# A change to a kernel

A Trainium2 kernel in raw Bass. Each change is traced through the code before it is run; then its result is given, and at the end why.

## The inputs

From the reference program:

~~~python
kernel_name = 'mk_prb_d1_jaxref_r8_880fde'
_drawn_inputs = setup_inputs
def setup_inputs(seed: int=0):
    np.random.seed(seed)
    _w = jnp.asarray
    def _L0_attn_setup():
        import jax, jax.numpy as jnp
        import numpy as np
        N_HEADS = 16
        D_HEAD = 128
        D_MODEL = 256
        MAXLEN = 256
        key = jax.random.key(seed)
        ks = jax.random.split(key, 9)
        b, t = (2, 256)
        hd = N_HEADS * D_HEAD
        init = 0.02
        return {'x': jax.random.normal(ks[0], (b, t, D_MODEL), dtype=jnp.float32), 'Wq': jax.random.normal(ks[1], (D_MODEL, hd), dtype=jnp.float32) * init, 'bq': jnp.zeros((hd,), dtype=jnp.float32), 'Wk': jax.random.normal(ks[2], (D_MODEL, hd), dtype=jnp.float32) * init, 'bk': jnp.zeros((hd,), dtype=jnp.float32), 'Wv': jax.random.normal(ks[3], (D_MODEL, hd), dtype=jnp.float32) * init, 'bv': jnp.zeros((hd,), dtype=jnp.float32), 'Wo': jax.random.normal(ks[4], (hd, D_MODEL), dtype=jnp.float32) * init, 'bo': jnp.zeros((D_MODEL,), dtype=jnp.float32)}
    _L0_attn_in = _L0_attn_setup()
    def _L0_ffn_setup():
        import jax, jax.numpy as jnp
        import numpy as np
        TOPK = 6
        CAP = 128
        ROUTE_SCALE = 1.0
        key = jax.random.key(seed)
        k = jax.random.split(key, 6)
        B, T, C = (2, 256, 256)
        E, H, HS = (64, 32, 64)
        std = 0.01
        return {'x': jax.random.normal(k[0], (B, T, C), jnp.float32), 'w_gate': jax.random.normal(k[1], (C, E), jnp.float32) * std, 'w_shared_up': jax.random.normal(k[2], (C, 2 * HS), jnp.float32) * std, 'w_shared_down': jax.random.normal(k[3], (HS, C), jnp.float32) * std, 'w_up': jax.random.normal(k[4], (E, C, 2 * H), jnp.float32) * std, 'w_down': jax.random.normal(k[5], (E, H, C), jnp.float32) * std}
    _L0_ffn_in = _L0_ffn_setup()
    _d = {'L0_attn_x': _L0_attn_in['x'], 'L0_attn_Wq': _L0_attn_in['Wq'], 'L0_attn_bq': _L0_attn_in['bq'], 'L0_attn_Wk': _L0_attn_in['Wk'], 'L0_attn_bk': _L0_attn_in['bk'], 'L0_attn_Wv': _L0_attn_in['Wv'], 'L0_attn_bv': _L0_attn_in['bv'], 'L0_attn_Wo': _L0_attn_in['Wo'], 'L0_attn_bo': _L0_attn_in['bo'], 'L0_ffn_w_gate': _L0_ffn_in['w_gate'], 'L0_ffn_w_shared_up': _L0_ffn_in['w_shared_up'], 'L0_ffn_w_shared_down': _L0_ffn_in['w_shared_down'], 'L0_ffn_w_up': _L0_ffn_in['w_up'], 'L0_ffn_w_down': _L0_ffn_in['w_down']}
    _x0 = _d['L0_attn_x']
    _d['L0_attn_x'] = jax.random.normal(jax.random.fold_in(jax.random.key(seed), 1), (4, 1024, 256), dtype=_x0.dtype)
    del _x0
    return _d
def setup_inputs(seed=0):
    import zlib
    import numpy as np
    out = dict(_drawn_inputs(seed))
    spreads = {'L0_attn_bq': (0.0, 0.8),
     'L0_attn_bk': (0.0, 0.8),
     'L0_attn_bv': (0.0, 0.1),
     'L0_attn_bo': (0.0, 0.1)}
    factors = {'L0_attn_Wq': 8.0,
     'L0_attn_Wk': 8.0,
     'L0_ffn_w_gate': 8.0,
     'L0_ffn_w_shared_up': 8.0,
     'L0_ffn_w_shared_down': 8.0,
     'L0_ffn_w_up': 8.0,
     'L0_ffn_w_down': 8.0}
    for name, (base, spread) in spreads.items():
        noise = np.random.default_rng([zlib.crc32(name.encode()), seed]).standard_normal(out[name].shape)
        drawn = base * np.exp(spread * noise) if base else spread * noise
        out[name] = jnp.asarray(drawn.astype(out[name].dtype))
    for name, factor in factors.items():
        out[name] = (out[name] * factor).astype(out[name].dtype)
    return out
~~~

## The kernel

This version passes the check below. Parts that the changes do not touch are left out, as marked.

~~~python
from contextlib import ExitStack
import concourse.bass as bass
from concourse import mybir
F32 = mybir.dt.float32
BF16 = mybir.dt.bfloat16
F16 = mybir.dt.float16
RMAX = bass.bass_isa.ReduceOp.max
U32 = mybir.dt.uint32
ALU = mybir.AluOpType
ACT = mybir.ActivationFunctionType
AX = mybir.AxisListType
P = 128
TOPK = 6
CAP = 128
EPS = 1e-5
MASKED = -3.0e38
LOGIT_LOW, LOGIT_HIGH = -104.0, 16.7
XN_BOUND = 16.0
TOP = 15
O_SHIFT = 2.0 ** -10
def causal_attention_with_moe(nc, x, Wq, bq, Wk, bk, Wv, bv, Wo, bo, w_gate, w_sup, w_sdown, w_up, w_down, out):
    B, T, C = x.shape
    HD = Wq.shape[1]
    D = 128
    H = HD // D
    SCALE = float(D) ** -0.5
    KC = C // P
    NT = B * T // P
    TB = T // P
    TPH = T // H
    E = w_gate.shape[1]
    HE = w_down.shape[1]
    HS = w_sdown.shape[0]
    G4 = 4
    NG = NT // G4
    EG = 4
    SLOTS = E * CAP
    assert C == 256 and T == 1024 and H == 16 and E == 64 and EG * HE == P and H * D == HD
    xn_d = nc.dram_tensor("xn_rows", (NT * P, C), F32, kind="Internal").ap()
    xnT_d = nc.dram_tensor("xn_columns", (P, 2, KC, NT * P), F16, kind="Internal").ap()
    routed_d = nc.dram_tensor("routed", (P, NT, C), F32, kind="Internal").ap()
    disp_d = nc.dram_tensor("dispatched", (SLOTS, C), F32, kind="Internal").ap()
    eout_d = nc.dram_tensor("expert_out", (SLOTS + P, C), F32, kind="Internal").ap()
    x_v = x.rearrange("b (t p) c -> p (b t) c", p=P)
    out_v = out.rearrange("b (t p) c -> p (b t) c", p=P)
    with ExitStack() as ctx:
        def sb(name, shape, dt=F32):
            return ctx.enter_context(nc.sbuf_tensor(name, shape, dt))
        def sem(name):
            return ctx.enter_context(nc.semaphore(name))
# ... lines 51 to 53 left out
        ident = sb("ident", [P, P])
# ... lines 55 to 76 left out
        ps_s = ctx.enter_context(nc.psum_tensor("ps_s", [P, 2, 2 * 512], F32))
        ps_t = ctx.enter_context(nc.psum_tensor("ps_t", [P, 2, 512], F32))
        ps_o = ctx.enter_context(nc.psum_tensor("ps_o", [P, 512], F32))
        ps_y = ctx.enter_context(nc.psum_tensor("ps_y", [P, 512], F32))
# ... lines 81 to 123 left out
        max_step = sem("max_step")
        max_ready = sem("max_ready")
        p_ready = sem("p_ready")
        t_done = sem("t_done")
        t_high = sem("t_high")
        t_ready = sem("t_ready")
        o_done = sem("o_done")
        o_high = sem("o_high")
        o_ready = sem("o_ready")
# ... lines 133 to 163 left out
        eo_stored = sem("eo_stored")
# ... lines 165 to 172 left out
        def psb(name, shape, dt=F32):
            return pro.enter_context(nc.sbuf_tensor(name, shape, dt))
# ... lines 175 to 222 left out
        vh = sb("vh", [P, 2, 2, TB * D], F16)
# ... lines 224 to 227 left out
        yscale = sb("yscale", [P, TB])
        tmp = ExitStack()
        prob = tmp.enter_context(nc.sbuf_tensor("prob", [P, 2, T], F32))
        probT = tmp.enter_context(nc.sbuf_tensor("probT", [P, 2, 2, T], F16))
        oT = tmp.enter_context(nc.sbuf_tensor("oT", [P, 2, 2, P], F16))
        oF = tmp.enter_context(nc.sbuf_tensor("oF", [P, 2, P], F32))
        tmp.close()
# ... lines 235 to 241 left out
        eo = sb("eo", [P, 2, EG, C])
        W_IN = 16 * 8
        WSTEPS = 8 + 9 + 7
        T_RING = [("T", 0, 0), ("T", 1, 0), ("T", 2, 0), ("V", 0, 0), ("T", 3, 0), ("V", 1, 0)]
        T_RING += [("T", j, c) for j in range(4, TB) for c in range(2)]
        V_RING = [n for n, (what, _, _) in enumerate(T_RING) if what == "V"]
        RING = len(T_RING)
        def ring_count(i, n, project=True):
            left_out = 0 if project else sum(what == "V" for what, _, _ in T_RING[:n])
            return RING * i + n - left_out + 3
        def bank_count(i, n, project=True):
            m = n - 2
            while not project and m >= 0 and T_RING[m][0] == "V":
                m -= 2
            return RING * i + n + 1 if m < 0 else ring_count(i, m, project)
        S_SLOT = [0, 1, 0, 0, 0, 1, 0, 1]
        block = ctx.enter_context(nc.Block())
        views = [Wq.rearrange("(k p) n -> p k n", p=P), Wk.rearrange("(k p) n -> p k n", p=P),
                 Wv.rearrange("(k p) n -> p k n", p=P), Wo.rearrange("(h d) c -> d h c", d=D)]
        @block.sync
        def _(sp):
            sp.dma_start(resid[:, 0:NT // 2, :], x_v[:, 0:NT // 2, :]).then_inc(x_in, 16)
            sp.dma_start(resid[:, NT // 2:, :], x_v[:, NT // 2:, :]).then_inc(x_in, 16)
            sp.dma_start(w_gs[:, :, 0:E], w_gate.rearrange("(k p) n -> p k n", p=P)).then_inc(w_in, 16)
            sp.dma_start(w_gs[:, :, E:], w_sup.rearrange("(k p) n -> p k n", p=P)).then_inc(w_in, 16)
            for n in range(2):
                sp.dma_start(stg[n].rearrange("p (k n) -> p k n", k=KC), views[n]).then_inc(wload[n], 16)
            for n in range(2):
                sp.dma_start(w_sd[n * HS:(n + 1) * HS, :], w_sdown).then_inc(w_in, 16)
            sp.dma_start(bqT[:], bq.rearrange("(m d) -> d m", d=D)).then_inc(w_in, 16)
            sp.dma_start(bkT[:], bk.rearrange("(m d) -> d m", d=D)).then_inc(w_in, 16)
            sp.dma_start(bvT[:], bv.rearrange("(m d) -> d m", d=D)).then_inc(w_in, 16)
            sp.dma_start(cvec[:], bo.partition_broadcast(P)).then_inc(w_in, 16)
            with sp.Fori(0, NG) as g:
                sp.wait_ge(xn_ready, G4 * g + G4)
                sp.dma_start(xn_d.rearrange("(t p) c -> p t c", p=P)[:, bass.ds(g * G4, G4), :], xn[:]).then_inc(xn_stored, 16)
                sp.wait_ge(xn_low, KC * g + KC)
                for n in range(2):
                    sp.dma_start(xnT_d[:, n, :, bass.ds(g * (G4 * P), G4 * P)], xnth[:, n, :, :]).then_inc(xt_stored, 16)
            sp.wait_ge(const_ready, 1)
            zv = disp_d.rearrange("(n p r) c -> n p (r c)", p=P, r=4)
            for n in range(SLOTS // (4 * P)):
                sp.dma_start(zv[n], zeros[:]).then_inc(zero_stored, 16)
            sp.dma_start(eout_d[SLOTS:SLOTS + P, :], zeros[:, 0:C]).then_inc(zero_stored, 16)
            sp.wait_ge(xt_stored, 32 * NG)
            def load_xT(b):
                if b:
                    sp.wait_ge(t_done, ring_count(H * b - 2, V_RING[1]))
                for n in range(2):
                    sp.dma_start(xT[:, n, :, :], xnT_d[:, n, :, b * T:(b + 1) * T]).then_inc(xT_in, 16)
            sp.wait_ge(route_ready, 2)
            load_xT(0)
            load_xT(1)
            sp.wait_ge(scattered, 16 * TOPK * NT)
            sp.wait_ge(y_added, TB * H + 1)
            rows_v = disp_d.rearrange("(g e p) c -> p g e c", e=EG, p=P)
            up_v = w_up.rearrange("e (k p) n -> p e k n", p=P)
            down_v = w_down.rearrange("(g e) h c -> (e h) g c", e=EG)
            def load_experts(g, first):
                for u in range(2):
                    if not first:
                        sp.wait_ge(et_done, 2 * g + u - 1)
                    sp.dma_start(ex[:, u, :, :], rows_v[:, bass.ds(2 * g + u, 1), :, :].rearrange("p a e c -> p (a e) c")).then_inc(ex_in[u], 16)
                for u in range(2):
                    if not first:
                        sp.wait_ge(eu_done, 2 * g + u - 1)
                    for e in range(EG):
                        sp.dma_start(eup[:, u, e, :, :], up_v[:, bass.ds((2 * g + u) * EG + e, 1), :, :].rearrange("p a k n -> p (a k) n")).then_inc(eup_in[u], 16)
                for u in range(2):
                    if not first:
                        sp.wait_ge(ed_done, 2 * g + u - 1)
                    sp.dma_start(edn[:, u, :], down_v[:, bass.ds(2 * g + u, 1), :].rearrange("p a c -> p (a c)")).then_inc(edn_in[u], 16)
            load_experts(0, True)
            with sp.Fori(1, E // EG // 2) as g:
                load_experts(g, False)
            for b in range(2, B):
                load_xT(b)
        @block.gpsimd
        def _(pool):
            pool.memset(zeros[:], 0.0).then_inc(const_ready, 1)
            pool.memset(ident[:], 0.0).then_inc(fill_ready, 1)
            pool.memset(identb[:], 0.0).then_inc(fill_ready, 1)
            pool.memset(causal[:], 0.0).then_inc(fill_ready, 1)
# ... lines 325 to 418 left out
        def _(pe):
# ... lines 420 to 424 left out
            NGS = E + 2 * HS
# ... lines 426 to 440 left out
            def group(g, before, after):
                pe.wait_ge(xt_ready, KC * g + KC)
                if before:
                    pe.wait_ge(hs_ready, g)
                for t in range(G4):
                    for k in range(KC):
                        mm = pe.matmul(g_ps[t // 2][:, (t % 2) * NGS:(t % 2 + 1) * NGS], xnt[:, k, t * P:(t + 1) * P],
                                       w_gs[:, k, :], start=(k == 0), stop=(k == KC - 1))
                mm.then_inc(g_done, 1)
                if before:
                    shared_down(g - 1, before == 1)
                if after:
                    transpose_x(g + 1)
                pe.wait_ge(hs_ready, g + 1)
                for n in range(2):
                    mm = pe.transpose(ps_t[:, 0, n * P:(n + 1) * P], sh[:, 2 * n:2 * n + 2, :].rearrange("p t h -> p (t h)"), ident[:])
                mm.then_inc(ht_done, 1)
# ... lines 458 to 480 left out
            PASSES = ((0, 0), (0, 1), (1, 0))
            def project_q(i, s, h):
                for m in range(H):
                    if m % (H // 2) == 0:
                        pe.wait_ge(k_ready, 2 * i + 2 * m // H + 1)
                    for n, (a, c) in enumerate(PASSES):
                        for k in range(KC):
                            mm = pe.matmul(ps_s[:, 1, m * TPH:(m + 1) * TPH], wq[:, a, k, m * D:(m + 1) * D],
                                           xT[:, c, k, bass.ds(h * TPH, TPH)], start=(n + k == 0), stop=(n + k == 3))
                    if m % (H // 2) == H // 2 - 1:
                        mm.then_inc(q_done, 1)
# ... lines 492 to 498 left out
            def project_v(h, half, bank):
                for r in range(4):
                    tok = (4 * half + r) * P
                    for n, (a, c) in enumerate(PASSES):
                        for k in range(KC):
                            mm = pe.matmul(ps_t[:, bank, r * D:(r + 1) * D], xT[:, a, k, tok:tok + P],
                                           wv[:, c, k, bass.ds(h * D, D)], start=(n + k == 0), stop=(n + k == 3))
                mm.then_inc(t_done, 1)
            def scores(u, j):
                w = (j + 1) * P
                slot = S_SLOT[j]
                for lo in range(0, w, 512):
                    hi = min(w, lo + 512)
                    for n, (a, c) in enumerate(PASSES):
                        mm = pe.matmul(ps_s[:, slot, lo:hi], qT[:, u, a, j * P:(j + 1) * P], kT[:, u, c, lo:hi],
                                       start=(n == 0), stop=(n == 2 and hi < w))
                pe.matmul(ps_s[:, slot, j * P:w], identb[:], causal[:], start=False, stop=True).then_inc(s_done, 1)
            def transposes(i, j, project):
                pe.wait_ge(p_ready, TB * i + j + 1)
                for n, (what, jj, c) in enumerate(T_RING):
                    if what != "T" or jj != j:
                        continue
                    pe.wait_ge(t_ready, bank_count(i, n, project))
                    for r in range(4 * c, min(4 * c + 4, j + 1)):
                        mm = pe.transpose(ps_t[:, n % 2, (r - 4 * c) * P:(r - 4 * c + 1) * P],
                                          prob[:, j % 2, r * P:(r + 1) * P], ident[:])
                    mm.then_inc(t_done, 1)
            def pv(i, u, j, project):
                last = max(n for n, (what, jj, _) in enumerate(T_RING) if what == "T" and jj == j)
                pe.wait_ge(t_ready, ring_count(i, last, project))
                pe.wait_ge(o_high, TB * i + j + 1)
                for r in range(j + 1):
                    for n, (a, c) in enumerate(PASSES):
                        mm = pe.matmul(ps_o[:, 0:P], vh[:, u, a, r * D:(r + 1) * D], probT[:, j % 2, c, r * P:(r + 1) * P],
                                       start=(r + n == 0), stop=(r == j and n == 2))
                mm.then_inc(o_done, 1)
            def project_y(i, h, j):
                pe.wait_ge(o_ready, TB * i + j + 1)
                pe.wait_ge(y_added, TB * i + j + 1)
                for n, (a, c) in enumerate(PASSES):
                    mm = pe.matmul(ps_y[:, 0:C], oT[:, j % 2, a, :], wo[:, c, bass.ds(h, 1), :].rearrange("p a c -> p (a c)"),
                                   start=(n == 0), stop=(n == 2))
                mm.then_inc(y_done, 1)
            BEFORE = (-2, -1, 0, 2, 3, 1, 4, 5)
            def scores_free(i, j, project):
                if j == 5 and project:
                    pe.wait_ge(qf_ready, 2 * i + 4)
                else:
                    pe.wait_ge(p_ready, TB * i + BEFORE[j] + 1)
            def step(i, u, j, project, ahead, first=False):
                un = 1 - u
                if j < TB - 1:
                    transposes(i, j + 1, project)
                elif ahead:
                    transposes(i + 1, 0, True)
                def next_v(half):
                    pe.wait_ge(t_ready, bank_count(i, V_RING[half]))
                    project_v((i + 1) % H, half, V_RING[half] % 2)
                if project and j == 0:
                    pe.wait_ge(xT_in, 32 * ((i + 1) // H) + 32)
                    pe.wait_ge(p_ready, TB * i + 2)
                    project_k(un, (i + 1) % H)
                if project and j in (1, 2):
                    next_v(j - 1)
                if j < TB - 3:
                    scores_free(i, j + 3, project)
                    scores(u, j + 3)
                elif ahead:
                    if j == TB - 3:
                        pe.wait_ge(q_ready, 2 * i + 4)
                        pe.wait_ge(k_ready, 2 * i + 4)
                    scores_free(i + 1, j + 3 - TB, True)
                    scores(un, j + 3 - TB)
                if project and j == 1:
                    project_q(i + 1, un, (i + 1) % H)
                pv(i, u, j, project)
                if not first:
                    if j:
                        project_y(i, i % H, j - 1)
                    else:
                        project_y(i - 1, (i - 1) % H, TB - 1)
                if j == TB - 1 and not ahead:
                    project_y(i, i % H, j)
            def attention(i0, heads, last):
                def steps(i, u, lo, hi, project=True, ahead=True):
                    for j in range(lo, hi):
                        step(i, u, j, project, ahead)
                step(i0, 0, 0, True, True, first=True)
                with pe.Fori(i0 // 2, (i0 + heads) // 2 - 1) as ip:
                    steps(2 * ip, 0, 1, TB)
                    steps(2 * ip + 1, 1, 0, TB)
                    steps(2 * ip + 2, 0, 0, 1)
                i = i0 + heads - 2
                steps(i, 0, 1, TB)
                steps(i + 1, 1, 0, TB, project=not last, ahead=False)
            def first_scores(i):
# ... lines 595 to 597 left out
                scores(0, 1)
                pe.wait_ge(p_ready, TB * i + 1)
                scores(0, 2)
                transposes(i, 0, True)
            pe.wait_ge(route_ready, 2)
            pe.wait_ge(xT_in, 32)
            pe.wait_ge(wsplit, 4)
# ... lines 605 to 616 left out
            def experts(g, first):
                for u in range(2):
                    n = 2 * g + u
                    pe.wait_ge(ex_in[u], 16 * (g + 1))
                    if not first:
                        pe.wait_ge(eo_a, 2 * g)
                        pe.wait_ge(eo_d, 2 * g)
                    for e in range(EG):
                        for k in range(KC):
                            mm = pe.transpose(ex_ps[u][e // 2][:, ((e % 2) * KC + k) * P:((e % 2) * KC + k + 1) * P],
                                              ex[:, u, e, k * P:(k + 1) * P], ident[:])
                    mm.then_inc(et_done, 1)
                for u in range(2):
                    n = 2 * g + u
                    pe.wait_ge(eup_in[u], 16 * EG * (g + 1))
                    pe.wait_ge(eta_ready, n + 1)
                    pe.wait_ge(etd_ready, n + 1)
                    for e in range(EG):
                        for k in range(KC):
                            mm = pe.matmul(ps_t[:, u, e * 2 * HE:(e + 1) * 2 * HE], exT[:, u, e, k, :], eup[:, u, e, k, :],
                                           start=(k == 0), stop=(k == KC - 1))
                    mm.then_inc(eu_done, 1)
                for u in range(2):
                    n = 2 * g + u
                    pe.wait_ge(eh_ready, n + 1)
                    pe.transpose(h_ps[u][:, 0:P], eh[:, u, :, :].rearrange("p e h -> p (e h)"), ident[:]).then_inc(eht_done, 1)
                for u in range(2):
                    n = 2 * g + u
                    pe.wait_ge(edn_in[u], 16 * (g + 1))
                    pe.wait_ge(eht_ready, 2 * g + 2)
                    for e in range(EG):
                        mm = pe.matmul(out_ps[u][e], ehT[e * HE:(e + 1) * HE, u, :],
                                       edn[e * HE:(e + 1) * HE, u, :], start=True, stop=True)
                    mm.then_inc(ed_done, 1)
# ... lines 651 to 658 left out
        def _(act):
# ... lines 660 to 667 left out
            def copy_xt(g):
                act.wait_ge(xt_done, g + 1)
                for k in range(KC):
                    nc.scalar.copy(xnt[:, k, :], ps_s[:, 0, k * 512:(k + 1) * 512]).then_inc(xt_ready, 1)
            def group(g, before, after):
                if before:
                    act.wait_ge(xt_stored, 32 * g)
                act.wait_ge(xt_ready, KC * g + KC)
                nc.scalar.copy(xnth[:, 0, :, :], xnt[:]).then_inc(xn_high, 1)
                act.wait_ge(z_step, 2 * g + 2)
                for n in range(2):
                    src = ps_s[:, 1, n * 512:n * 512 + 2 * (E + 2 * HS)].rearrange("p (t n) -> p t n", t=2)[:, :, E + HS:]
                    nc.scalar.activation(sg[:, 2 * n:2 * n + 2, :], src, ACT.Exp, scale=-1.0).then_inc(g_exp, 1)
                if after:
                    act.wait_ge(xn_low, KC * g + KC)
                    copy_xt(g + 1)
                act.wait_ge(ht_done, g + 1)
                nc.scalar.copy(hsT[:], ps_t[:, 0, 0:2 * P]).then_inc(ht_ready, 1)
# ... lines 686 to 693 left out
            group(NG - 1, True, False)
            act.wait_ge(z_read, 2 * NG)
            nc.scalar.activation(wexp[:], v8all[:, :, 0:TOPK], ACT.Exp, scale=-1.0).then_inc(logit_exp, 1)
            def softmax_exp(i, j):
                act.wait_ge(max_ready, TB * i + j + 1)
                w = (j + 1) * P
                nc.scalar.activation(prob[:, j % 2, 0:w], ps_s[:, S_SLOT[j], 0:w], ACT.Exp, bias=nmax[:, j:j + 1],
                                     scale=logit_scale[:], accum_out=rsum[:, j:j + 1]).then_inc(p_ready, 1)
            def high_transposed(i, j, project):
                for n, (what, jj, c) in enumerate(T_RING):
                    if what == "T" and jj == j:
                        act.wait_ge(t_done, ring_count(i, n, project))
                        w = min(4, j + 1 - 4 * c) * P
                        nc.scalar.copy(probT[:, j % 2, 0, 4 * c * P:4 * c * P + w], ps_t[:, n % 2, 0:w]).then_inc(t_high, 1)
            def high_k(i, u, h):
                for half in range(2):
                    act.wait_ge(k_done, 2 * i + half + 1)
                    nc.scalar.copy(hold_a[:, 1 + half:2 + half], logit_scale[:])
                    cols = slice(half * 512, (half + 1) * 512)
                    nc.scalar.activation(kT[:, u, 0, cols], ps_s[:, 1, cols], ACT.Identity, bias=bkT[:, bass.ds(h, 1)]).then_inc(k_high, 1)
            def high_q(i, u):
                act.wait_ge(qf_ready, 2 * i + 2)
                nc.scalar.copy(qT[:, u, 0, :], qf[:]).then_inc(q_high, 1)
            def high_v(done, u, half, bank):
                act.wait_ge(t_done, done)
                nc.scalar.copy(vh[:, u, 0, half * 512:(half + 1) * 512], ps_t[:, bank, :]).then_inc(t_high, 1)
            def step(i, u, j, project, ahead, first=False):
                un = 1 - u
                if j < TB - 1:
                    high_transposed(i, j + 1, project)
                elif ahead:
                    high_transposed(i + 1, 0, True)
                if project and j in (1, 2):
                    high_v(ring_count(i, V_RING[j - 1]), un, j - 1, V_RING[j - 1] % 2)
                if project and j == 0:
                    high_k(i + 1, un, (i + 1) % H)
                if j == 1:
                    softmax_exp(i, 4)
                if 3 <= j < TB - 2:
                    softmax_exp(i, j + 2)
                elif j >= TB - 2 and ahead:
                    softmax_exp(i + 1, j + 2 - TB)
                act.wait_ge(o_done, TB * i + j + 1)
                nc.scalar.activation(oT[:, j % 2, 0, :], ps_o[:, 0:P], ACT.Copy, scale=O_SHIFT)
                nc.scalar.activation(oF[:, j % 2, :], ps_o[:, 0:P], ACT.Copy, scale=O_SHIFT).then_inc(o_high, 1)
                if j == 0:
                    softmax_exp(i, 3)
                if j == TB - 1 and ahead:
                    softmax_exp(i + 1, 2)
                if project and j == 1:
                    high_q(i + 1, un)
            def attention(i0, heads, last):
                def steps(i, u, lo, hi, project=True, ahead=True):
                    for j in range(lo, hi):
                        step(i, u, j, project, ahead)
                step(i0, 0, 0, True, True, first=True)
                with act.Fori(i0 // 2, (i0 + heads) // 2 - 1) as ip:
                    steps(2 * ip, 0, 1, TB)
                    steps(2 * ip + 1, 1, 0, TB)
                    steps(2 * ip + 2, 0, 0, 1)
                i = i0 + heads - 2
                steps(i, 0, 1, TB)
                steps(i + 1, 1, 0, TB, project=not last, ahead=False)
            act.wait_ge(wscale_step, WSTEPS)
            nc.scalar.copy(hold_a[:, 0:1], logit_scale[:]).then_inc(o_high, 1)
            high_k(0, 0, 0)
            high_v(1, 0, 0, 0)
            high_v(2, 0, 1, 1)
            high_q(0, 0)
            softmax_exp(0, 0)
            softmax_exp(0, 1)
            high_transposed(0, 0, True)
            softmax_exp(0, 2)
            attention(0, H, False)
            def experts(g, first):
                for u in range(2):
                    n = 2 * g + u
                    act.wait_ge(et_done, n + 1)
                    nc.scalar.copy(exT[:, u, 0:2, :, :].rearrange("p e k s -> p (e k s)"), ps_s[:, u, 0:512]).then_inc(eta_ready, 1)
                for u in range(2):
                    n = 2 * g + u
                    act.wait_ge(eu_done, n + 1)
                    src = ps_t[:, u, 0:EG * 2 * HE].rearrange("p (e n) -> p e n", e=EG)[:, :, 0:HE]
                    nc.scalar.activation(eg[:, u, :, :], src, ACT.Exp, scale=-1.0).then_inc(eg_exp, 1)
                for u in range(2):
                    n = 2 * g + u
                    act.wait_ge(eht_done, n + 1)
                    nc.scalar.copy(ehT[:, u, :], (ps_o, ps_y)[u][:, 0:P]).then_inc(eht_ready, 1)
                for u in range(2):
                    n = 2 * g + u
                    act.wait_ge(ed_done, n + 1)
                    if not first:
                        act.wait_ge(eo_stored, 32 * g)
                    src = ps_t[:, :, 0:C] if u else ps_s[:, 0, :].rearrange("p (e c) -> p e c", e=2)[:, :, 0:C]
                    nc.scalar.copy(eo[:, u, 0:2, :], src).then_inc(eo_a, 1)
                for u in range(2):
                    n = 2 * g + u
                    act.wait_ge(eo_a, n + 1)
                    act.wait_ge(eo_d, n + 1)
                    dst = eout_d[0:SLOTS, :].rearrange("(g e p) c -> p g e c", e=EG, p=P)
                    act.dma_start(dst[:, bass.ds(n, 1), :, :].rearrange("p a e c -> p (a e) c"), eo[:, u, :, :]).then_inc(eo_stored, 16)
            experts(0, True)
            with act.Fori(1, E // EG // 2) as g:
                experts(g, False)
            softmax_exp(H, 0)
            softmax_exp(H, 1)
            high_transposed(H, 0, True)
            softmax_exp(H, 2)
            attention(H, (B - 1) * H, True)
        @block.vector
        def _(dve):
            V = nc.vector
# ... lines 806 to 928 left out
            def step(ins):
                count[0] += 1
                ins.then_inc(route_step, 1)
                dve.wait_ge(route_step, count[0])
# ... lines 933 to 992 left out
            def low_q(i, u, half):
                dve.wait_ge(q_high, i + 1)
                cols = slice(half * 512, (half + 1) * 512)
                V.tensor_tensor(qT[:, u, 1, cols], qf[:, cols], qT[:, u, 0, cols], ALU.subtract).then_inc(q_ready, 1)
            def low_k(i, u, h):
                for half in range(2):
                    dve.wait_ge(k_high, 2 * i + half + 1)
                    cols = slice(half * 512, (half + 1) * 512)
                    V.scalar_tensor_tensor(kT[:, u, 1, cols], ps_s[:, 1, cols], bkT[:, bass.ds(h, 1)], kT[:, u, 0, cols],
                                           ALU.add, ALU.subtract).then_inc(k_ready, 1)
            def low_v(high, u, half, bank):
                dve.wait_ge(t_high, high)
                part_v = slice(half * 512, (half + 1) * 512)
                V.tensor_tensor(vh[:, u, 1, part_v], ps_t[:, bank, :], vh[:, u, 0, part_v], ALU.subtract).then_inc(t_ready, 1)
            def block_max(i, j):
                dve.wait_ge(s_done, TB * i + j + 1)
                V.tensor_reduce(nmax0[:, j:j + 1], ps_s[:, S_SLOT[j], 0:(j + 1) * P], AX.X, ALU.max, negate=True).then_inc(max_step, 1)
                dve.wait_ge(max_step, TB * i + j + 1)
                V.tensor_tensor(nmax[:, j:j + 1], nmax0[:, j:j + 1], logit_scale[:], ALU.mult).then_inc(max_ready, 1)
            def low_transposed(i, j, project):
                for n, (what, jj, c) in enumerate(T_RING):
                    if what == "T" and jj == j:
                        dve.wait_ge(t_high, ring_count(i, n, project))
                        w = min(4, j + 1 - 4 * c) * P
                        cols = slice(4 * c * P, 4 * c * P + w)
                        V.tensor_tensor(probT[:, j % 2, 1, cols], ps_t[:, n % 2, 0:w], probT[:, j % 2, 0, cols],
                                        ALU.subtract).then_inc(t_ready, 1)
            def invert_sum(i, j):
                dve.wait_ge(p_ready, TB * i + j + 1)
                V.reciprocal(rinv[:, j:j + 1], rsum[:, j:j + 1]).then_inc(r_step, 1)
            def scale_of_y(i, j):
                dve.wait_ge(r_step, TB * i + j + 1)
                V.tensor_tensor(yscale[:, j:j + 1], rinv[:, j:j + 1], out_scale[:], ALU.mult).then_inc(r_ready, 1)
            def add_y(i, b, j):
                dve.wait_ge(y_done, TB * i + j + 1)
                dve.wait_ge(r_ready, TB * i + j + 1)
                row = resid[:, bass.ds(b * TB + j, 1), :].rearrange("p a c -> p (a c)")
                V.scalar_tensor_tensor(out=row, in0=ps_y[:, 0:C], scalar=yscale[:, j:j + 1], in1=row,
                                       op0=ALU.mult, op1=ALU.add).then_inc(y_added, 1)
            def step(i, u, j, project, ahead, first=False):
                un = 1 - u
                ib, jb = (i, j - 1) if j else (i - 1, TB - 1)
                if not first:
                    invert_sum(ib, jb)
                if j < TB - 1:
                    low_transposed(i, j + 1, project)
                elif ahead:
                    low_transposed(i + 1, 0, True)
                if not first:
                    scale_of_y(ib, jb)
                if project and j == 0:
                    low_k(i + 1, un, (i + 1) % H)
                if project and j in (1, 2):
                    low_v(ring_count(i, V_RING[j - 1]), un, j - 1, V_RING[j - 1] % 2)
                if j < TB - 3:
                    block_max(i, j + 3)
                elif ahead:
                    block_max(i + 1, j + 3 - TB)
                if project and j == 1:
                    full_q(i + 1)
                dve.wait_ge(o_high, TB * i + j + 2)
                V.tensor_tensor(oT[:, j % 2, 1, :], oF[:, j % 2, :], oT[:, j % 2, 0, :], ALU.subtract).then_inc(o_ready, 1)
                if not first:
                    add_y(ib, ib // H, jb)
                if project and j in (2, 3):
                    low_q(i + 1, un, j - 2)
                if j == TB - 1 and not ahead:
                    invert_sum(i, j)
                    scale_of_y(i, j)
                    add_y(i, i // H, j)
            def attention(i0, heads, last):
                def steps(i, u, lo, hi, project=True, ahead=True):
                    for j in range(lo, hi):
                        step(i, u, j, project, ahead)
                step(i0, 0, 0, True, True, first=True)
                with dve.Fori(i0 // 2, (i0 + heads) // 2 - 1) as ip:
                    steps(2 * ip, 0, 1, TB)
                    steps(2 * ip + 1, 1, 0, TB)
                    steps(2 * ip + 2, 0, 0, 1)
                i = i0 + heads - 2
                steps(i, 0, 1, TB)
                steps(i + 1, 1, 0, TB, project=not last, ahead=False)
# ... lines 1075 to 1080 left out
            block_max(0, 0)
            block_max(0, 1)
            block_max(0, 2)
            low_transposed(0, 0, True)
            attention(0, H, False)
            def experts(g, first):
                for u in range(2):
                    n = 2 * g + u
                    dve.wait_ge(et_done, n + 1)
                    V.tensor_copy(exT[:, u, 2:4, :, :].rearrange("p e k s -> p (e k s)"), ps_s[:, u, 512:1024]).then_inc(etd_ready, 1)
                for u in range(2):
                    n = 2 * g + u
                    up = ps_t[:, u, 0:EG * 2 * HE].rearrange("p (e n) -> p e n", e=EG)
                    dve.wait_ge(eg_exp, n + 1)
                    V.tensor_scalar(eg[:, u], eg[:, u], 1.0, None, ALU.add).then_inc(eh_step, 1)
                    dve.wait_ge(eh_step, 3 * n + 1)
                    V.reciprocal(eh[:, u], eg[:, u]).then_inc(eh_step, 1)
                    dve.wait_ge(eh_step, 3 * n + 2)
                    V.tensor_tensor(eg[:, u], up[:, :, 0:HE], eh[:, u], ALU.mult).then_inc(eh_step, 1)
                    dve.wait_ge(eh_step, 3 * n + 3)
                    V.tensor_tensor(eh[:, u], up[:, :, HE:], eg[:, u], ALU.mult).then_inc(eh_ready, 1)
                for u in range(2):
                    n = 2 * g + u
                    dve.wait_ge(ed_done, n + 1)
                    if not first:
                        dve.wait_ge(eo_stored, 32 * g)
                    if u:
                        V.tensor_copy(eo[:, u, 2, :], ps_o[:, 0:C])
                        V.tensor_copy(eo[:, u, 3, :], ps_y[:, 0:C]).then_inc(eo_d, 1)
                    else:
                        V.tensor_copy(eo[:, u, 2:4, :], ps_s[:, 1, :].rearrange("p (e c) -> p e c", e=2)[:, :, 0:C]).then_inc(eo_d, 1)
# ... lines 1112 to 1114 left out
            block_max(H, 0)
            block_max(H, 1)
            block_max(H, 2)
            low_transposed(H, 0, True)
            attention(H, (B - 1) * H, True)
            dve.wait_ge(routed_in, 16 * B)
            dve.wait_ge(y_added, TB * B * H + 1)
# ... lines 1122 to 1124 left out
_INS = ["L0_attn_x", "L0_attn_Wq", "L0_attn_bq", "L0_attn_Wk", "L0_attn_bk", "L0_attn_Wv", "L0_attn_bv", "L0_attn_Wo",
        "L0_attn_bo", "L0_ffn_w_gate", "L0_ffn_w_shared_up", "L0_ffn_w_shared_down", "L0_ffn_w_up", "L0_ffn_w_down"]
def kernel(**inputs):
# ... lines 1128 to 1133 left out
    for name in _INS:
        a = _np.ascontiguousarray(inputs[name])
        arrays[f"in_{name}_dram"] = a
        args.append(nc.dram_tensor(f"in_{name}_dram", a.shape, _mybir.dt.from_np(a.dtype), kind="ExternalInput").ap())
    shape = inputs["L0_attn_x"].shape
    args.append(nc.dram_tensor("out_0_dram", shape, _mybir.dt.from_np(_np.dtype("float32")), kind="ExternalOutput").ap())
# ... lines 1140 to 1143 left out
~~~

## The check

Each version is built for the chip and then run in the instruction-level simulator with its race detector on. The run must end, and the outputs must be finite and agree with the reference within bounds. A version can fail by a data race, a semaphore race, a deadlock, NaN or inf, wrong values, a read of memory that it has not written, or a refusal by the build. The simulator fills memory that was never written with NaN and refuses most reads of bytes that still belong to an earlier tile. The race detector takes semaphore waits and drains, with what follows from them, as order. Queue order serves between TensorE's matmuls and transposes, except in the row-tile case below; on another engine it does not order a compute instruction's write after an earlier compute instruction's read, whatever the distance. It also counts as data races, when nothing orders them, two engines on one PSUM bank and 32-partition quadrant, reads included; two matmuls from different row tiles of one tiling mode into one bank and quadrant; and two Pool instructions in which different Q7 cores both read or both write the same 16 partitions, the cores being counted from each operand's start partition. A wait on an engine's compute instruction covers its earlier compute instructions. Most reads of SBUF or PSUM bytes last written under another tensor's name are refused, padding included.

## Change 1, to the kernel above

~~~diff
--- before.py
+++ after.py
@@ -124,9 +124,12 @@
         max_step = sem("max_step")
         max_ready = sem("max_ready")
         p_ready = sem("p_ready")
-        t_done = sem("t_done")
-        t_high = sem("t_high")
-        t_ready = sem("t_ready")
+        p_high = sem("p_high")
+        p_low = sem("p_low")
+        pT_in = sem("pT_in")
+        v_done = sem("v_done")
+        v_high = sem("v_high")
+        v_ready = sem("v_ready")
         o_done = sem("o_done")
         o_high = sem("o_high")
         o_ready = sem("o_ready")
@@ -228,7 +231,8 @@
         yscale = sb("yscale", [P, TB])
         tmp = ExitStack()
         prob = tmp.enter_context(nc.sbuf_tensor("prob", [P, 2, T], F32))
-        probT = tmp.enter_context(nc.sbuf_tensor("probT", [P, 2, 2, T], F16))
+        prob16 = tmp.enter_context(nc.sbuf_tensor("prob16", [P, 2, 2 * T], F16))
+        probT = tmp.enter_context(nc.sbuf_tensor("probT", [P, 2, 2 * TB, P], F16))
         oT = tmp.enter_context(nc.sbuf_tensor("oT", [P, 2, 2, P], F16))
         oF = tmp.enter_context(nc.sbuf_tensor("oF", [P, 2, P], F32))
         tmp.close()
@@ -242,18 +246,6 @@
         eo = sb("eo", [P, 2, EG, C])
         W_IN = 16 * 8
         WSTEPS = 8 + 9 + 7
-        T_RING = [("T", 0, 0), ("T", 1, 0), ("T", 2, 0), ("V", 0, 0), ("T", 3, 0), ("V", 1, 0)]
-        T_RING += [("T", j, c) for j in range(4, TB) for c in range(2)]
-        V_RING = [n for n, (what, _, _) in enumerate(T_RING) if what == "V"]
-        RING = len(T_RING)
-        def ring_count(i, n, project=True):
-            left_out = 0 if project else sum(what == "V" for what, _, _ in T_RING[:n])
-            return RING * i + n - left_out + 3
-        def bank_count(i, n, project=True):
-            m = n - 2
-            while not project and m >= 0 and T_RING[m][0] == "V":
-                m -= 2
-            return RING * i + n + 1 if m < 0 else ring_count(i, m, project)
         S_SLOT = [0, 1, 0, 0, 0, 1, 0, 1]
         block = ctx.enter_context(nc.Block())
         views = [Wq.rearrange("(k p) n -> p k n", p=P), Wk.rearrange("(k p) n -> p k n", p=P),
@@ -286,12 +278,24 @@
             sp.wait_ge(xt_stored, 32 * NG)
             def load_xT(b):
                 if b:
-                    sp.wait_ge(t_done, ring_count(H * b - 2, V_RING[1]))
+                    sp.wait_ge(v_done, 2 * H * b)
                 for n in range(2):
                     sp.dma_start(xT[:, n, :, :], xnT_d[:, n, :, b * T:(b + 1) * T]).then_inc(xT_in, 16)
             sp.wait_ge(route_ready, 2)
             load_xT(0)
+            def transpose_probs(i, first=False):
+                for j in range(TB):
+                    n = TB * i + j
+                    sp.wait_ge(p_low, n + 1)
+                    if not first or j > 1:
+                        sp.wait_ge(o_done, n - 1)
+                    sp.dma_start_transpose(out=probT[:, j % 2, 0:2 * (j + 1), :],
+                                           in_=prob16[:, j % 2, 0:2 * (j + 1) * P]).then_inc(pT_in, 16)
+            transpose_probs(0, True)
+            with sp.Fori(1, H - 1) as i:
+                transpose_probs(i)
             load_xT(1)
+            transpose_probs(H - 1)
             sp.wait_ge(scattered, 16 * TOPK * NT)
             sp.wait_ge(y_added, TB * H + 1)
             rows_v = disp_d.rearrange("(g e p) c -> p g e c", e=EG, p=P)
@@ -314,8 +318,12 @@
             load_experts(0, True)
             with sp.Fori(1, E // EG // 2) as g:
                 load_experts(g, False)
-            for b in range(2, B):
-                load_xT(b)
+            for b in range(2, B + 1):
+                with sp.Fori((b - 1) * H, b * H - 1) as i:
+                    transpose_probs(i)
+                if b < B:
+                    load_xT(b)
+                transpose_probs(b * H - 1)
         @block.gpsimd
         def _(pool):
             pool.memset(zeros[:], 0.0).then_inc(const_ready, 1)
@@ -503,7 +511,7 @@
                         for k in range(KC):
                             mm = pe.matmul(ps_t[:, bank, r * D:(r + 1) * D], xT[:, a, k, tok:tok + P],
                                            wv[:, c, k, bass.ds(h * D, D)], start=(n + k == 0), stop=(n + k == 3))
-                mm.then_inc(t_done, 1)
+                mm.then_inc(v_done, 1)
             def scores(u, j):
                 w = (j + 1) * P
                 slot = S_SLOT[j]
@@ -513,23 +521,12 @@
                         mm = pe.matmul(ps_s[:, slot, lo:hi], qT[:, u, a, j * P:(j + 1) * P], kT[:, u, c, lo:hi],
                                        start=(n == 0), stop=(n == 2 and hi < w))
                 pe.matmul(ps_s[:, slot, j * P:w], identb[:], causal[:], start=False, stop=True).then_inc(s_done, 1)
-            def transposes(i, j, project):
-                pe.wait_ge(p_ready, TB * i + j + 1)
-                for n, (what, jj, c) in enumerate(T_RING):
-                    if what != "T" or jj != j:
-                        continue
-                    pe.wait_ge(t_ready, bank_count(i, n, project))
-                    for r in range(4 * c, min(4 * c + 4, j + 1)):
-                        mm = pe.transpose(ps_t[:, n % 2, (r - 4 * c) * P:(r - 4 * c + 1) * P],
-                                          prob[:, j % 2, r * P:(r + 1) * P], ident[:])
-                    mm.then_inc(t_done, 1)
-            def pv(i, u, j, project):
-                last = max(n for n, (what, jj, _) in enumerate(T_RING) if what == "T" and jj == j)
-                pe.wait_ge(t_ready, ring_count(i, last, project))
+            def pv(i, u, j):
+                pe.wait_ge(pT_in, 16 * (TB * i + j + 1))
                 pe.wait_ge(o_high, TB * i + j + 1)
                 for r in range(j + 1):
                     for n, (a, c) in enumerate(PASSES):
-                        mm = pe.matmul(ps_o[:, 0:P], vh[:, u, a, r * D:(r + 1) * D], probT[:, j % 2, c, r * P:(r + 1) * P],
+                        mm = pe.matmul(ps_o[:, 0:P], vh[:, u, a, r * D:(r + 1) * D], probT[:, j % 2, c * (j + 1) + r, :],
                                        start=(r + n == 0), stop=(r == j and n == 2))
                 mm.then_inc(o_done, 1)
             def project_y(i, h, j):
@@ -547,13 +544,9 @@
                     pe.wait_ge(p_ready, TB * i + BEFORE[j] + 1)
             def step(i, u, j, project, ahead, first=False):
                 un = 1 - u
-                if j < TB - 1:
-                    transposes(i, j + 1, project)
-                elif ahead:
-                    transposes(i + 1, 0, True)
                 def next_v(half):
-                    pe.wait_ge(t_ready, bank_count(i, V_RING[half]))
-                    project_v((i + 1) % H, half, V_RING[half] % 2)
+                    pe.wait_ge(v_ready, 2 * i + half + 1)
+                    project_v((i + 1) % H, half, half)
                 if project and j == 0:
                     pe.wait_ge(xT_in, 32 * ((i + 1) // H) + 32)
                     pe.wait_ge(p_ready, TB * i + 2)
@@ -571,7 +564,7 @@
                     scores(un, j + 3 - TB)
                 if project and j == 1:
                     project_q(i + 1, un, (i + 1) % H)
-                pv(i, u, j, project)
+                pv(i, u, j)
                 if not first:
                     if j:
                         project_y(i, i % H, j - 1)
@@ -598,7 +591,6 @@
                 scores(0, 1)
                 pe.wait_ge(p_ready, TB * i + 1)
                 scores(0, 2)
-                transposes(i, 0, True)
             pe.wait_ge(route_ready, 2)
             pe.wait_ge(xT_in, 32)
             pe.wait_ge(wsplit, 4)
@@ -694,17 +686,19 @@
             group(NG - 1, True, False)
             act.wait_ge(z_read, 2 * NG)
             nc.scalar.activation(wexp[:], v8all[:, :, 0:TOPK], ACT.Exp, scale=-1.0).then_inc(logit_exp, 1)
-            def softmax_exp(i, j):
+            def softmax_exp(i, j, first=False):
                 act.wait_ge(max_ready, TB * i + j + 1)
+                if not (first and j < 2):
+                    act.wait_ge(p_low, TB * i + j - 1)
                 w = (j + 1) * P
                 nc.scalar.activation(prob[:, j % 2, 0:w], ps_s[:, S_SLOT[j], 0:w], ACT.Exp, bias=nmax[:, j:j + 1],
                                      scale=logit_scale[:], accum_out=rsum[:, j:j + 1]).then_inc(p_ready, 1)
-            def high_transposed(i, j, project):
-                for n, (what, jj, c) in enumerate(T_RING):
-                    if what == "T" and jj == j:
-                        act.wait_ge(t_done, ring_count(i, n, project))
-                        w = min(4, j + 1 - 4 * c) * P
-                        nc.scalar.copy(probT[:, j % 2, 0, 4 * c * P:4 * c * P + w], ps_t[:, n % 2, 0:w]).then_inc(t_high, 1)
+            def high_p(i, j, first=False):
+                act.wait_ge(p_ready, TB * i + j + 1)
+                if not (first and j < 2):
+                    act.wait_ge(pT_in, 16 * (TB * i + j - 1))
+                w = (j + 1) * P
+                nc.scalar.copy(prob16[:, j % 2, 0:w], prob[:, j % 2, 0:w]).then_inc(p_high, 1)
             def high_k(i, u, h):
                 for half in range(2):
                     act.wait_ge(k_done, 2 * i + half + 1)
@@ -715,16 +709,12 @@
                 act.wait_ge(qf_ready, 2 * i + 2)
                 nc.scalar.copy(qT[:, u, 0, :], qf[:]).then_inc(q_high, 1)
             def high_v(done, u, half, bank):
-                act.wait_ge(t_done, done)
-                nc.scalar.copy(vh[:, u, 0, half * 512:(half + 1) * 512], ps_t[:, bank, :]).then_inc(t_high, 1)
+                act.wait_ge(v_done, done)
+                nc.scalar.copy(vh[:, u, 0, half * 512:(half + 1) * 512], ps_t[:, bank, :]).then_inc(v_high, 1)
             def step(i, u, j, project, ahead, first=False):
                 un = 1 - u
-                if j < TB - 1:
-                    high_transposed(i, j + 1, project)
-                elif ahead:
-                    high_transposed(i + 1, 0, True)
                 if project and j in (1, 2):
-                    high_v(ring_count(i, V_RING[j - 1]), un, j - 1, V_RING[j - 1] % 2)
+                    high_v(2 * i + j + 2, un, j - 1, j - 1)
                 if project and j == 0:
                     high_k(i + 1, un, (i + 1) % H)
                 if j == 1:
@@ -736,10 +726,18 @@
                 act.wait_ge(o_done, TB * i + j + 1)
                 nc.scalar.activation(oT[:, j % 2, 0, :], ps_o[:, 0:P], ACT.Copy, scale=O_SHIFT)
                 nc.scalar.activation(oF[:, j % 2, :], ps_o[:, 0:P], ACT.Copy, scale=O_SHIFT).then_inc(o_high, 1)
+                if j == 1:
+                    high_p(i, 4)
+                if 3 <= j < TB - 2:
+                    high_p(i, j + 2)
+                elif j >= TB - 2 and ahead:
+                    high_p(i + 1, j + 2 - TB)
                 if j == 0:
                     softmax_exp(i, 3)
+                    high_p(i, 3)
                 if j == TB - 1 and ahead:
                     softmax_exp(i + 1, 2)
+                    high_p(i + 1, 2)
                 if project and j == 1:
                     high_q(i + 1, un)
             def attention(i0, heads, last):
@@ -760,10 +758,12 @@
             high_v(1, 0, 0, 0)
             high_v(2, 0, 1, 1)
             high_q(0, 0)
-            softmax_exp(0, 0)
-            softmax_exp(0, 1)
-            high_transposed(0, 0, True)
+            softmax_exp(0, 0, True)
+            softmax_exp(0, 1, True)
+            high_p(0, 0, True)
+            high_p(0, 1, True)
             softmax_exp(0, 2)
+            high_p(0, 2)
             attention(0, H, False)
             def experts(g, first):
                 for u in range(2):
@@ -797,8 +797,10 @@
                 experts(g, False)
             softmax_exp(H, 0)
             softmax_exp(H, 1)
-            high_transposed(H, 0, True)
+            high_p(H, 0)
+            high_p(H, 1)
             softmax_exp(H, 2)
+            high_p(H, 2)
             attention(H, (B - 1) * H, True)
         @block.vector
         def _(dve):
@@ -1001,22 +1003,19 @@
                     V.scalar_tensor_tensor(kT[:, u, 1, cols], ps_s[:, 1, cols], bkT[:, bass.ds(h, 1)], kT[:, u, 0, cols],
                                            ALU.add, ALU.subtract).then_inc(k_ready, 1)
             def low_v(high, u, half, bank):
-                dve.wait_ge(t_high, high)
+                dve.wait_ge(v_high, high)
                 part_v = slice(half * 512, (half + 1) * 512)
-                V.tensor_tensor(vh[:, u, 1, part_v], ps_t[:, bank, :], vh[:, u, 0, part_v], ALU.subtract).then_inc(t_ready, 1)
+                V.tensor_tensor(vh[:, u, 1, part_v], ps_t[:, bank, :], vh[:, u, 0, part_v], ALU.subtract).then_inc(v_ready, 1)
             def block_max(i, j):
                 dve.wait_ge(s_done, TB * i + j + 1)
                 V.tensor_reduce(nmax0[:, j:j + 1], ps_s[:, S_SLOT[j], 0:(j + 1) * P], AX.X, ALU.max, negate=True).then_inc(max_step, 1)
                 dve.wait_ge(max_step, TB * i + j + 1)
                 V.tensor_tensor(nmax[:, j:j + 1], nmax0[:, j:j + 1], logit_scale[:], ALU.mult).then_inc(max_ready, 1)
-            def low_transposed(i, j, project):
-                for n, (what, jj, c) in enumerate(T_RING):
-                    if what == "T" and jj == j:
-                        dve.wait_ge(t_high, ring_count(i, n, project))
-                        w = min(4, j + 1 - 4 * c) * P
-                        cols = slice(4 * c * P, 4 * c * P + w)
-                        V.tensor_tensor(probT[:, j % 2, 1, cols], ps_t[:, n % 2, 0:w], probT[:, j % 2, 0, cols],
-                                        ALU.subtract).then_inc(t_ready, 1)
+            def low_p(i, j):
+                dve.wait_ge(p_high, TB * i + j + 1)
+                w = (j + 1) * P
+                V.tensor_tensor(prob16[:, j % 2, w:2 * w], prob[:, j % 2, 0:w], prob16[:, j % 2, 0:w],
+                                ALU.subtract).then_inc(p_low, 1)
             def invert_sum(i, j):
                 dve.wait_ge(p_ready, TB * i + j + 1)
                 V.reciprocal(rinv[:, j:j + 1], rsum[:, j:j + 1]).then_inc(r_step, 1)
@@ -1034,16 +1033,12 @@
                 ib, jb = (i, j - 1) if j else (i - 1, TB - 1)
                 if not first:
                     invert_sum(ib, jb)
-                if j < TB - 1:
-                    low_transposed(i, j + 1, project)
-                elif ahead:
-                    low_transposed(i + 1, 0, True)
                 if not first:
                     scale_of_y(ib, jb)
                 if project and j == 0:
                     low_k(i + 1, un, (i + 1) % H)
                 if project and j in (1, 2):
-                    low_v(ring_count(i, V_RING[j - 1]), un, j - 1, V_RING[j - 1] % 2)
+                    low_v(2 * i + j + 2, un, j - 1, j - 1)
                 if j < TB - 3:
                     block_max(i, j + 3)
                 elif ahead:
@@ -1054,6 +1049,16 @@
                 V.tensor_tensor(oT[:, j % 2, 1, :], oF[:, j % 2, :], oT[:, j % 2, 0, :], ALU.subtract).then_inc(o_ready, 1)
                 if not first:
                     add_y(ib, ib // H, jb)
+                if j == 0:
+                    low_p(i, 3)
+                elif j == 1:
+                    low_p(i, 4)
+                elif 3 <= j < TB - 2:
+                    low_p(i, j + 2)
+                elif j >= TB - 2 and ahead:
+                    low_p(i + 1, j + 2 - TB)
+                    if j == TB - 1:
+                        low_p(i + 1, 2)
                 if project and j in (2, 3):
                     low_q(i + 1, un, j - 2)
                 if j == TB - 1 and not ahead:
@@ -1081,7 +1086,9 @@
             block_max(0, 0)
             block_max(0, 1)
             block_max(0, 2)
-            low_transposed(0, 0, True)
+            low_p(0, 0)
+            low_p(0, 1)
+            low_p(0, 2)
             attention(0, H, False)
             def experts(g, first):
                 for u in range(2):
@@ -1115,7 +1122,9 @@
             block_max(H, 0)
             block_max(H, 1)
             block_max(H, 2)
-            low_transposed(H, 0, True)
+            low_p(H, 0)
+            low_p(H, 1)
+            low_p(H, 2)
             attention(H, (B - 1) * H, True)
             dve.wait_ge(routed_in, 16 * B)
             dve.wait_ge(y_added, TB * B * H + 1)
~~~

### Trace

1. Hunks in order.
- Semaphores: `t_done/t_high/t_ready` go; `p_high, p_low, pT_in, v_done, v_high, v_ready` arrive.
- Buffers: `prob16` [P,2,2T] F16 is added inside `tmp`; `probT` becomes [P,2,2*TB,P] F16.
- The T_RING helpers go.
- SP: `load_xT` waits on `v_done`; `transpose_probs` issues DMA transposes `prob16` to `probT`, incrementing `pT_in` by 16.
- PE: `transposes` is removed; `pv` waits on `pT_in`; V keeps ps_t bank `half`.
- ACT: `softmax_exp` waits on `p_low`; `high_p` writes the F16 high part; `high_transposed` goes.
- DVE: `low_p` writes the low part; `low_transposed` goes.
- The prologue and batch-1 restart calls follow suit.

2. Is the transpose legal? Source and destination are F16 in SBUF, issued from SP, 128 partitions, width 2(j+1)·128. The Trainium skill requires 2-byte data, HWDGE and an SBUF destination; all hold. Printed transposes come from SP alone, so two issuing streams do not meet. `probT[:, j%2, c*(j+1)+r, :]` is block c·(j+1)+r of the source: high blocks 0..j, low blocks j+1..2j+1. `low_p` writes w:2w with w=(j+1)·128, which agrees. Every byte read is written first: `p_low` follows `p_high`.

3. V counts. The prologue projects head 0, so v_done is 2. Step i=0, j=1 calls `high_v(3,...)`, j=2 `high_v(4,...)`; PE waits `v_ready` 1 and 2 before reusing banks 0 and 1. At i=14 the counts are 31 and 32. `load_xT(1)` needs 32, met at i=14, j=2, after the last xT reads by k and q of head 15. For the experts' writes of ps_t, `eta_ready` and `etd_ready` cover earlier ACT and DVE reads. The counts close. Lines 605 to 616, which start head 0, are left out.

4. Does the order hang? At the start PE makes scores 0 and 1, then 2 after p_ready=1. ACT does exp 0, exp 1, high_p 0, high_p 1; exp 2 needs p_low=1. DVE has done three block_max calls, then low_p(0,0), so p_low=1. `high_p(0,2)` needs pT_in 16, from transpose 0. pv(0) needs pT_in 16; ACT raises o_high, exp 3 (p_low 2), high_p 3 (pT_in 32).

Middle trip, j=5 of head 0: exp 7 needs p_low 6, given by low_p(5) at DVE j=3; high_p 7 needs pT_in 96, and transpose 5 needs o_done 4. At j=7: exp(1,2) needs p_low 9, from DVE j=6; high_p(1,2) needs transpose 8, which needs o_done 7. Head 15: transpose (15,0) sits behind `load_xT(1)`, whose count arrived at i=14. Nothing hangs.

5. WAR on prob and prob16. exp n overwrites prob after p_low=n-1, so low_p(n-2) is done, and with it high_p(n-2), for which it waited. high_p n overwrites prob16 after pT_in=16(n-1), intended to mean transposes 0..n-2 have read. probT is rewritten after o_done n-1, so pv(n-2) has finished. These close if pT_in means what it is taken to mean.

6. Does `pT_in` at 16(n-1) mean that transposes 0..n-2 landed? Only if no later transpose can already be counting on it before those have landed. Transpose n is issued after `p_low` n+1 and `o_done` n-1. p_low n+1 follows high_p(n), which waited pT_in 16(n-1): transposes through n-2. Transpose n-1 is covered by neither wait, so n-1 and n may be in flight together.

The first trip shows it without any prior condition. `high_p(0,0,True)` and `high_p(0,1,True)` skip the pT_in wait, and `if not first or j > 1` skips o_done. SP therefore issues transpose 0 after p_low=1 and transpose 1 after p_low=2. Neither waits for transpose 0 to complete. Then `act.wait_ge(pT_in, 16)` in `high_p(0,2)` and `pe.wait_ge(pT_in, 16)` in pv(0) can be met by increments from either.

The Trainium skill says that completion is not FIFO per issuing engine and that two DMAs in flight sharing one semaphore let a wait pass before the first has landed. It asks for one semaphore per in-flight slot. The printed kernel does that for `ex_in[u]`, `eup_in[u]` and `edn_in[u]`; `pT_in` is single. Sharing one queue does not close this. It is a semaphore race, at head 0.

7. Does prob16 disturb the overlay after `tmp.close()`? Per partition tmp was 8192+8192+1024+1024 = 18432 bytes; it is now 26624. The seven lines 235 to 241 are left out; the names used but not shown are ex, eup, edn, exT, eg, eh, ehT. From their uses, in F32, they take 8192+4096+2048+8192+3·1024 = 25600 bytes. If they are placed from tmp's start, `eo` begins at 25600, and `oF` now occupies 25600 to 26623, over `eo[:, 0, 0, :]`.

ACT's last eo stores are n=14 and 15. Its last wait, `eo_stored` 32·7, covers through n=13. Then batch 1 writes oF after o_done, with no printed wait on the last stores. That would be a data race of the DMA read with the ACT write, conditional on unseen allocation, and later than step 6.

8. Remaining places. rsum[j] is rewritten by exp of the next head after p_low counts that follow `invert_sum` in DVE order. PSUM traffic on ps_t now consists of V alone, gated by v_done, v_high, v_ready. Restart at H: `high_p(H,0)` needs pT_in 16(8H-1), reachable, since SP has issued all of batch 0. SP reaches batch-1 transposes only after its expert loads, which PE drains by itself.

9. Ranking. The shared `pT_in` is met first, within head 0, because nothing orders transpose 1 after transpose 0 completes while two waits ask for 16. The oF and eo overlap comes only after the experts and rests on layout. Counts, shapes and liveness close. The forecast is a semaphore race on `pT_in`, with a data race as the alternative.

Verdict before the run: it fails with a semaphore race (chance of passing: 8 in 100).

### Result

The version failed with a semaphore race.

~~~text
SemaphoreRace: Activation (I-5058) waits for semaphore $148 pT_in >= 16, which can be met by SP (I-119) (incremented it to 16) and also by SP (I-121) (incremented it to 32): on hardware the wait may pass after either.
~~~

## Trying a fix

Step 6 found this: `high_p(0, 2)` waits for `pT_in` 16, which SP's transpose 0 (I-119) or transpose 1 (I-121) may meet. A count per `j % 2` slot cures it. Step 7's overlay is mended too: last `eo` stores against batch 1's `oF`, with an unseen layout, so likely.

~~~diff
--- before.py
+++ after.py
@@ -127,5 +127,5 @@
         p_high = sem("p_high")
         p_low = sem("p_low")
-        pT_in = sem("pT_in")
+        pT_in = [sem(f"pT_in{u}") for u in range(2)]
         v_done = sem("v_done")
         v_high = sem("v_high")
@@ -291,5 +291,5 @@
                         sp.wait_ge(o_done, n - 1)
                     sp.dma_start_transpose(out=probT[:, j % 2, 0:2 * (j + 1), :],
-                                           in_=prob16[:, j % 2, 0:2 * (j + 1) * P]).then_inc(pT_in, 16)
+                                           in_=prob16[:, j % 2, 0:2 * (j + 1) * P]).then_inc(pT_in[j % 2], 16)
             transpose_probs(0, True)
             with sp.Fori(1, H - 1) as i:
@@ -523,5 +523,5 @@
                 pe.matmul(ps_s[:, slot, j * P:w], identb[:], causal[:], start=False, stop=True).then_inc(s_done, 1)
             def pv(i, u, j):
-                pe.wait_ge(pT_in, 16 * (TB * i + j + 1))
+                pe.wait_ge(pT_in[j % 2], 16 * (TB // 2 * i + j // 2 + 1))
                 pe.wait_ge(o_high, TB * i + j + 1)
                 for r in range(j + 1):
@@ -697,5 +697,5 @@
                 act.wait_ge(p_ready, TB * i + j + 1)
                 if not (first and j < 2):
-                    act.wait_ge(pT_in, 16 * (TB * i + j - 1))
+                    act.wait_ge(pT_in[j % 2], 16 * (TB // 2 * i + j // 2))
                 w = (j + 1) * P
                 nc.scalar.copy(prob16[:, j % 2, 0:w], prob[:, j % 2, 0:w]).then_inc(p_high, 1)
@@ -796,4 +796,5 @@
             with act.Fori(1, E // EG // 2) as g:
                 experts(g, False)
+            act.wait_ge(eo_stored, 32 * (E // EG // 2))
             softmax_exp(H, 0)
             softmax_exp(H, 1)
~~~

Each slot gets four transposes per head. Transpose n + 2 follows `p_low`, hence `high_p` of n + 2, which waited for transpose n to land, so one slot never has two in flight. The counts agree: `high_p(H, 0)` needs 64 completions, the slot's total after batch 0. The sixteen expert stores reach 256, so the added wait ends. The left-out prologue buffers under the enlarged overlay and the block order of the DMA transpose remain as risks. Chance of passing: 77 in 100.

The patched version passed the check.

The pass confirms that a count per `j % 2` slot cures the race; the patched version was not run on a chip. The `eo_stored` wait guesses at the left-out lines 235 to 241, and no run tested it alone. It gives up the overlap of the last stores with batch 1's `softmax_exp(H, 0)`. If only `oF` lies over `eo`, it could stand just before `attention(H, (B - 1) * H, True)`.

## Why change 1 failed

The deciding rule is the Trainium skill's: DMA completion is not FIFO per issuing engine, and two DMAs in flight on one semaphore can fill a count together, so each in-flight slot needs its own.

Before the change the transposes ran as `pe.transpose` and raised `t_done` by one on TensorE, which completes in program order, so a count named one transfer.

A chip could be harmed: by the skill's rule `high_p(0, 2)` may overwrite `prob16` during transpose 0, and `pv` may read an unfinished `probT` (not run).

The trace in hindsight. Step 6 decided it, and its account of the two waits for 16 holds.

Step 8 is false in "PSUM traffic on ps_t now consists of V alone": `experts` still writes `ps_t[:, u, ...]` and `group` transposes into `ps_t[:, 0, ...]`. Its "which PE drains by itself" is also false: PE's `experts` waits on ACT and DVE through `eta_ready`, `etd_ready`, `eh_ready`, `eht_ready`, `eo_a` and `eo_d`, though none of the printed waits there needs a batch-1 transpose.

Step 1 is false in "V keeps ps_t bank `half`": `V_RING` was [3, 5], so inside the loop `V_RING[half] % 2` gave bank 1 for both halves, and the change moves half 0 to bank 0.

Step 7's sums recount: 18432, 26624 and 25600 bytes, with `eo_stored` 32·7 = 224 covering n=13. Its placement rests on left-out lines. The patched version waits for `eo_stored` 32·8 = 256, all sixteen stores, so it lacks that fault. The repair without this wait was not run, so the overlap is likely, not shown. Step 3's start of head 0 also rests on left-out lines.

To carry over. When a change moves a handover from engine instructions to DMAs on one counting semaphore, check for each wait whether a DMA that it does not count can raise the semaphore. That is safe if the DMA is ordered after the wait, or after the completion of the DMAs that the wait counts. If it is ordered after neither, give each in-flight slot its own semaphore or add the missing order.
